# A change to a kernel

A Trainium2 kernel in raw Bass. Each change is traced through the code before it is run; then its result is given, and at the end why.

## The inputs

From the reference program:

~~~python
kernel_name = 'mk_seq_preln_d1_jaxref_r8_a2981b'
_drawn_inputs = setup_inputs
def setup_inputs(seed: int=0):
    np.random.seed(seed)
    _w = jnp.asarray
    def _L0_attn_setup():
        import jax, jax.numpy as jnp
        import numpy as np
        D_K, D_MODEL, NUM_HEADS = (64, 128, 16)
        def _xavier(key, shape):
            fan_in, fan_out = (shape[-2], shape[-1])
            limit = float(np.sqrt(6.0 / (fan_in + fan_out)))
            return jax.random.uniform(key, shape, jnp.float32, -limit, limit)
        key = jax.random.key(seed)
        kx, kq, kk, kv, ko = jax.random.split(key, 5)
        x = jax.random.normal(kx, (2, 256, D_MODEL), dtype=jnp.float32)
        w_q = _xavier(kq, (NUM_HEADS, D_MODEL, D_K))
        w_k = _xavier(kk, (NUM_HEADS, D_MODEL, D_K))
        w_v = _xavier(kv, (NUM_HEADS, D_MODEL, D_K))
        w_o = _xavier(ko, (NUM_HEADS * D_K, D_MODEL))
        return {'x': x, 'w_q': w_q, 'w_k': w_k, 'w_v': w_v, 'w_o': w_o}
    _L0_attn_in = _L0_attn_setup()
    def _L0_ffn_setup():
        import math
        import jax, jax.numpy as jnp
        import numpy as np
        B, S, D, F, E = (8, 256, 128, 512, 8)
        CAPACITY_FACTOR = 1.0
        key = jax.random.key(seed)
        k1, k2, k3, k4 = jax.random.split(key, 4)
        x = jax.random.normal(k1, (B, S, D), dtype=jnp.float32)
        Wr = jax.random.normal(k2, (D, E), dtype=jnp.float32) * (1.0 / math.sqrt(D))
        W1 = jax.random.normal(k3, (E, D, F), dtype=jnp.float32) * (1.0 / math.sqrt(D))
        W2 = jax.random.normal(k4, (E, F, D), dtype=jnp.float32) * (1.0 / math.sqrt(F))
        return {'x': x, 'Wr': Wr, 'W1': W1, 'W2': W2}
    _L0_ffn_in = _L0_ffn_setup()
    _d = {'L0_attn_x': _L0_attn_in['x'], 'L0_attn_w_q': _L0_attn_in['w_q'], 'L0_attn_w_k': _L0_attn_in['w_k'], 'L0_attn_w_v': _L0_attn_in['w_v'], 'L0_attn_w_o': _L0_attn_in['w_o'], 'L0_ffn_Wr': _L0_ffn_in['Wr'], 'L0_ffn_W1': _L0_ffn_in['W1'], 'L0_ffn_W2': _L0_ffn_in['W2']}
    _x0 = _d['L0_attn_x']
    _d['L0_attn_x'] = jax.random.normal(jax.random.fold_in(jax.random.key(seed), 1), (4, 1024, 128), dtype=_x0.dtype)
    del _x0
    return _d
def setup_inputs(seed=0):
    import zlib
    import numpy as np
    out = dict(_drawn_inputs(seed))
    spreads = {}
    factors = {}
    for name, (base, spread) in spreads.items():
        noise = np.random.default_rng([zlib.crc32(name.encode()), seed]).standard_normal(out[name].shape)
        drawn = base * np.exp(spread * noise) if base else spread * noise
        out[name] = jnp.asarray(drawn.astype(out[name].dtype))
    for name, factor in factors.items():
        out[name] = (out[name] * factor).astype(out[name].dtype)
    return out
~~~

## The kernel

This version passes the check below. Parts that the changes do not touch are left out, as marked.

~~~python
from contextlib import ExitStack
import concourse.bass as bass
from concourse import mybir
F32 = mybir.dt.float32
F32R = mybir.dt.float32r
I32 = mybir.dt.int32
U32 = mybir.dt.uint32
BF16 = mybir.dt.bfloat16
ALU = mybir.AluOpType
ACT = mybir.ActivationFunctionType
AX_X = mybir.AxisListType.X
P = 128
HALF = 512
EPS = 1e-5
OCTS = 4
def block_kernel(nc, x_in, w_q, w_k, w_v, w_o, w_r, w_1, w_2, out):
    B, S, D = x_in.shape
    H, _, DK = w_q.shape
    E, _, F = w_1.shape
# ... lines 20 to 22 left out
    KT = S // P
    HT = HALF // P
# ... lines 25 to 29 left out
    ST = CAP // P
    SCALE = 1.0 / float(DK) ** 0.5
    KC = DK + 1
# ... lines 33 to 40 left out
    W = D + 2
    slots_d = nc.dram_tensor("tokens_by_slot", (E * CAP, W), F32, kind="Internal").ap()
    out_rows = out.rearrange("b s d -> (b s) d")
    with ExitStack() as ctx:
        def sb(name, shape, dt=F32):
            return ctx.enter_context(nc.sbuf_tensor(name, shape, dt))
        def sem(name):
            return ctx.enter_context(nc.semaphore(name))
        x2 = sb("x2", [P, TT * W])[:, :].rearrange("p (t w) -> p t w", w=W)
        ring = sb("ring", [P, KT * S])
# ... lines 51 to 68 left out
        with ExitStack() as later:
            def sb_later(name, shape, dt=F32):
                return later.enter_context(nc.sbuf_tensor(name, shape, dt))
# ... lines 72 to 78 left out
        keysA = [[sb(f"keysA{i}{p}", [P, S], F32R) for p in range(2)] for i in range(2)]
        queriesA = [[sb(f"queriesA{i}{p}", [P, S], F32R) for p in range(2)] for i in range(2)]
        keysB = [[sb(f"keysB{i}{p}", [KC, S], F32R) for p in range(2)] for i in range(2)]
        queriesB = [[sb(f"queriesB{i}{p}", [KC, S], F32R) for p in range(2)] for i in range(2)]
        hT = sb("hT", [P, T])
        h2T = hT[:, 0:S]
        wst = [sb(f"wst{i}", [P, 6 * DK]) for i in range(2)]
        wo = [sb(f"wo{i}", [P, D]) for i in range(3)]
        h_high, h_low = (sb(n, [P, S], F32R) for n in ("h_high", "h_low"))
        w_high, w_low = ([sb(f"{n}{i}", [P, 4 * DK], F32R) for i in range(2)] for n in ("w_high", "w_low"))
        qk_high, qk_rest = ([sb(f"{n}{i}", [P, HALF], F32R) for i in range(2)] for n in ("qk_high", "qk_rest"))
        V = [sb(f"V{i}", [P, KT * P]) for i in range(2)]
        acc = [sb(f"acc{i}", [P, S]) for i in range(2)]
# ... lines 92 to 94 left out
        mxw = [sb(f"mxw{i}", [P, 2 * HT]) for i in range(2)]
        mxt = [sb(f"mxt{i}", [2 * HT, P], F32R) for i in range(2)]
        ones = sb("ones", [P, DK])
        XE = min(E, KT * S // (ST * W))
        def xe(e):
            at = (e % XE) * ST * W
            return ring[:, at:at + ST * W].rearrange("p (n w) -> p n w", w=W)
        def P_tile(kt, p):
            at = (2 * kt + p) * HALF
            return ring[:, at:at + HALF]
        def P_both(kt):
            return ring[:, kt * S:(kt + 1) * S]
        ps_w = ctx.enter_context(nc.psum_tensor("ps_w", [P, 2 * S], F32))
# ... lines 108 to 119 stand in the diff
        first_placed = [sem(f"first_placed{g}") for g in range(2)]
        x_loaded = [sem(f"x_loaded{b}") for b in range(B)]
        w_loaded = [sem(f"w_loaded{i}") for i in range(2)]
        wo_loaded = [sem(f"wo_loaded{i}") for i in range(3)]
# ... lines 124 to 138 left out
        qk_done = sem("qk_done")
# ... lines 140 to 146 left out
        m_done = [sem(f"m_done{p}") for p in range(2)]
        maxed = sem("maxed")
        c_turned = sem("c_turned")
        c_copied = sem("c_copied")
# ... lines 151 to 207 left out
        def turn_bank(b, g):
            return ps_s[g] if b == 0 else lent_turn
        def sums_bank(j, h):
            return lent_qk if (j, h) == (LAST, 0) else ps_s[2]
        end_heads = [[[lent_max, lent_turn]] * 2, [[lent_max, lent_turn], ps_s[0:2]]]
        end_sums = [lent_qk, ps_z]
        end_turns = [lent_qk, lent_max]
        centre_bank = [ps_s[0], ps_s[1], ps_s[2], ps_z]
# ... lines 216 to 225 stand in the diff
        CLEAR_FROM, CLEARED = 3, 2 * P
        LAST = PAIRS - 1
        def joint(j):
            return j < LAST - 1
# ... lines 230 to 250 left out
        def part_of(u):
            b, t0, nt = ROUTED[u]
            return slice(b * QT + t0, b * QT + t0 + nt)
# ... lines 254 to 262 left out
        def _(sp):
# ... lines 264 to 268 left out
            def load_weights(j, par):
                hp = j % HP
                view = wst[par][:, 0:4 * DK].rearrange("p (h t k) -> p h t k", h=2, t=2)
                if j == 0:
                    view = wst[par][:, 0:4 * DK].rearrange("p (t h k) -> p h t k", h=2, t=2)
                sp.dma_start(view[:, :, 0, :], wq_d[:, 2 * hp:2 * hp + 2, :]).then_inc(w_loaded[par], 16)
                sp.dma_start(view[:, :, 1, :], wk_d[:, 2 * hp:2 * hp + 2, :]).then_inc(w_loaded[par], 16)
                sp.dma_start(wst[par][:, 4 * DK:6 * DK].rearrange("p (h k) -> p h k", h=2),
# ... lines 277 to 282 left out
            load_weights(1, 1)
            load_wo(0)
            load_wo(1)
            load_tokens(2)
# ... lines 287 to 311 stand in the diff
                sp.dma_start(queriesB[0][1][0:DK, c].bitcast(F32),
                             first_rest_q[DK:P, c].bitcast(F32)).then_inc(first_placed[1], 16)
            def place(j, par, use):
                half, p = divmod(use, 2)
                c = slice(half * HALF, (half + 1) * HALF)
                s = use % 2
                upper_rows, lower_rows = slice(0, DK), slice(DK, P)
                hi, lo = (upper_rows, lower_rows) if p == 0 else (lower_rows, upper_rows)
                q, k = qk_high[s][0:DK, :].bitcast(F32), qk_high[s][DK:P, :].bitcast(F32)
                sp.wait_ge(qk_cast, 4 * (j - 1) + use + 1)
                if use < 3:
                    sp.dma_start(keysA[par][p][hi, c].bitcast(F32), k).then_inc(high_placed[s], 16)
                sp.dma_start(queriesA[par][p][hi, c].bitcast(F32), q).then_inc(high_placed[s], 16)
                sp.dma_start(queriesA[par][p][lo, c].bitcast(F32), q).then_inc(high_placed[s], 16)
                sp.dma_start(keysB[par][p][0:DK, c].bitcast(F32), k).then_inc(high_placed[s], 16)
                sp.wait_ge(qk_low, 4 * (j - 1) + use + 1)
                sp.dma_start(keysA[par][p][lo, c].bitcast(F32),
                             qk_rest[s][DK:P, :].bitcast(F32)).then_inc(low_placed[s], 16)
                sp.dma_start(queriesB[par][p][0:DK, c].bitcast(F32),
                             qk_rest[s][0:DK, :].bitcast(F32)).then_inc(low_placed[s], 16)
            def place_max(j, par, h):
                sp.wait_ge(c_copied, 2 * j + h + 1)
                for p in range(2):
                    sp.dma_start(queriesB[par][p][DK:KC, h * HALF:(h + 1) * HALF].bitcast(F32)
                                 .rearrange("o (t q) -> o t q", q=P),
                                 mxt[h][p * HT:(p + 1) * HT, :].bitcast(F32)).then_inc(c_placed, 16)
            def spread_sums(j):
                sp.wait_ge(recip_done, 4 * sums_no(j, 1))
                for h in range(2):
                    if j > 0:
                        sp.wait_ge(z_ready, 2 * (j - 1) + h + 1)
                    for p in range(2):
                        made = sums[p * DK + h * DK // 2:p * DK + (h + 1) * DK // 2, :]
                        for k in range(2):
                            sp.dma_start(by_sums[h][p * DK + k * DK // 2:p * DK + (k + 1) * DK // 2, :], made
                                         ).then_inc(spread[h], 16)
            def pair(j, par, b):
# ... lines 349 to 357 stand in the diff
                    load_weights(j + 2, par)
                if not last:
                    if not known(j, 0):
                        sp.wait_ge(scores_ready, 2 * UNITS * j)
                    for use in range(2 if known(j, 0) else 0, 4):
                        place(j + 1, nxt, use)
                if known(j, 0):
                    load_tokens(3)
                place_max(j, par, 1)
# ... lines 367 to 371 left out
                if not last:
                    place_max(j + 1, nxt, 0)
# ... lines 374 to 400 left out
        def _(pool):
# ... lines 402 to 409 left out
            for n in range(4):
                if n > 0:
                    pool.wait_ge(keys_filled, n)
                pool.memset(keysB[n // 2][n % 2][DK:KC, :].bitcast(F32), -1.0).then_inc(keys_filled, 1)
# ... lines 414 to 430 left out
                then(pool.tensor_tensor(y, y, t, ALU.mult))
                then(pool.tensor_tensor(t, moments[:, n, :, 0], y, ALU.mult))
                pool.tensor_scalar(t, t, -1.0, 0.0, ALU.mult, ALU.add).then_inc(root_ready, 1)
# ... lines 434 to 446 stand in the diff
                          channel_multiplier=1).then_inc(row_numbers, 1)
            def scatter(u, tiles):
                b, t0, nt = ROUTED[u]
# ... lines 450 to 458 left out
            def split_low_weights(j, par):
                pool.wait_ge(w_high_split, j - 1)
                pool.tensor_tensor(w_low[par][:, :], wst[par][:, 0:4 * DK], w_high[par][:, :].bitcast(F32),
                                   ALU.subtract).then_inc(w_low_split, 1)
            def split_low_tokens(b, g):
                pool.wait_ge(high_split, 2 * b + g + 1)
                c, at = slice(g * HALF, (g + 1) * HALF), b * S + g * HALF
                pool.tensor_tensor(h_low[:, c], hT[:, at:at + HALF], h_high[:, c].bitcast(F32),
                                   ALU.subtract).then_inc(low_split, 1)
# ... lines 468 to 509 left out
        def _(act):
            def copy_hT(b, g):
                n = 2 * b + g
                act.wait_ge(h_turned, n + 1)
                act.activation(hT[:, n * HALF:(n + 1) * HALF], turn_bank(b, g),
                               ACT.Copy).then_inc(hT_ready, 1)
            for g in range(2):
                copy_hT(0, g)
            def copy_h2T(b, g):
# ... lines 519 to 521 left out
                act.activation(h2T[:, g * HALF:(g + 1) * HALF], lent_turn, ACT.Copy).then_inc(h2T_ready, 1)
# ... lines 523 to 526 left out
            def normalise(n, b, g, tile, done):
# ... lines 528 to 531 left out
                ins.then_inc(done, 1)
# ... lines 533 to 537 left out
            def end_copy(h, k):
                at = (2 * h + k) * 2 * P
                act.wait_ge(end_turned, 2 * h + k + 1)
                act.activation(h2T[:, at:at + 2 * P], end_turns[k][:, 0:2 * P], ACT.Copy).then_inc(end_copied, 1)
            def copy_wr():
                act.wait_ge(wr_made, 1)
                act.activation(wr_c[:, :], lent_turn[:, 0:E], ACT.Copy).then_inc(wr_ready, 1)
            def clear_slots(n):
                act.wait_ge(blank_ready, 2)
# ... lines 547 to 556 stand in the diff
                if not (known(j, 1) and use < 2):
                    act.wait_ge(high_placed[s], (112 if s else 128) * (j - 1) + 64 * (use // 2))
                    act.wait_ge(qk_low, 4 * (j - 1) + use - 1)
                act.wait_ge(qk_done, 4 * j + use + 1)
                if use == 3:
                    act.activation(keysA[par][1][DK:P, HALF:S], bank[DK:P, :], ACT.Copy).then_inc(key_direct, 1)
                act.activation(qk_high[s][:, :], bank, ACT.Copy).then_inc(qk_cast, 1)
            def split_high_weights(j, par):
                act.wait_ge(w_loaded[par], 48 * (j // 2) + 48)
                act.activation(w_high[par][:, :], wst[par][:, 0:4 * DK], ACT.Copy).then_inc(w_high_split, 1)
            def split_high_tokens(b, g):
                act.wait_ge(hT_ready, 2 * b + g + 1)
                if b > 0:
                    act.wait_ge(qk_done, 4 * HP * b - 2 + 2 * g)
                c, at = slice(g * HALF, (g + 1) * HALF), b * S + g * HALF
                act.activation(h_high[:, c], hT[:, at:at + HALF], ACT.Copy).then_inc(high_split, 1)
            def copy_v(j, par, half, bank):
                act.wait_ge(v_done, 2 * j + half + 1)
                act.activation(V[par][:, half * HALF:(half + 1) * HALF], bank,
                               ACT.Copy).then_inc(v_copied, 1)
            def copy_max(j, h, bank):
                act.wait_ge(c_turned, 2 * j + h + 1)
                act.activation(mxt[h][:, :], bank[0:2 * HT, 0:P], ACT.Copy).then_inc(c_copied, 1)
            def copy_z(j, h):
# ... lines 581 to 583 left out
                act.activation(z[j % 2][h][:, :], ps_z[:, :], ACT.Copy).then_inc(z_copied, 1)
            def copy_sums_out(j, h):
# ... lines 586 to 588 left out
                elif (j, h) in ((LAST - 1, 1), (LAST, 0)):
                    act.wait_ge(z_ready, 2 * j + h)
                elif j > 0:
                    for g in range(2):
                        act.wait_ge(spread[g], 64 * j)
                act.activation(sums[:, :], sums_bank(j, h), ACT.Copy).then_inc(sums_copied, 1)
            def unit(j, oct, k):
# ... lines 596 to 601 left out
                act.activation(P_tile(kt, p), ps_s[k % 3][:, :], ACT.Exp, scale=SCALE).then_inc(exp_done, 1)
            def pair(j, par, b):
                nxt = 1 - par
                last = known(j, LAST)
                for oct in range(OCTS):
# ... lines 607 to 618 left out
                    elif oct < 2 and not last:
                        cast_qk(j + 1, nxt, 2 + oct)
# ... lines 621 to 624 left out
                    if oct in (0, 2) and not last:
                        copy_v(j + 1, nxt, oct // 2, lent_out)
                    if known(j, 0) and oct == 0:
                        cast_qk(1, 1, 2)
                    if oct == 1:
                        copy_max(j, 1, lent_max)
                    if oct == 3 and not last:
                        copy_max(j + 1, 0, lent_max)
# ... lines 633 to 644 left out
                    if early(j, 0) is not None and oct < 2:
                        first_norm(early(j, 0), oct)
                    if CLEAR_FROM <= j < CLEAR_FROM + E * CAP // CLEARED // OCTS:
                        clear_slots(OCTS * (j - CLEAR_FROM) + oct)
# ... lines 649 to 664 stand in the diff
            end_copy(0, 1)
            copy_z(LAST, 1)
            shares(B - 1)
            copy_sums_out(LAST, 1)
# ... lines 669 to 671 left out
            for e in range(E):
                act.wait_ge(w1_centred, e + 1)
                act.activation(w1_high[:, e * F:(e + 1) * F], centre_bank[e % 4], ACT.Copy).then_inc(w1_split, 1)
            def high_tokens(e):
# ... lines 676 to 678 left out
                act.activation(xeT_high[e % 2][:, :], ps_t[e % 2], ACT.Copy).then_inc(xeT_split, 1)
            ps_t = [lent_qk, lent_turn]
            high_tokens(0)
            for e in range(E):
                if e >= 2:
                    act.wait_ge(down_done, ST * (e - 1))
                for c in range(1, FC, 2):
                    act.wait_ge(up_done, e * FC + c + 1)
                    act.activation(rT[e % 2][:, c * HALF:(c + 1) * HALF], ps_s[1][:, :],
# ... lines 688 to 691 left out
        def _(dve):
# ... lines 693 to 724 left out
            def first_norm(g):
                for t in range(g * HT, (g + 1) * HT):
                    ins = dve.tensor_scalar(h_tok(0)[:, t, :], x_tile(0, t), moments[:, 0, t, 0:1],
                                            roots[:, 0, 1, t:t + 1], ALU.subtract, ALU.mult)
# ... lines 729 to 731 left out
            inverse_root(0, slice(0, QT))
# ... lines 733 to 742 left out
            def choose(u, bank):
# ... lines 744 to 748 left out
                then(dve.tensor_reduce(top, made, AX_X, ALU.max))
                dve.tensor_tensor(ex[:, t, :], made, wide(top, nt), ALU.subtract)
# ... lines 751 to 753 left out
                then(dve.tensor_reduce(first_e, marked, AX_X, ALU.min))
                dve.tensor_tensor(hot_of(u).rearrange("p (t e) -> p t e", e=E), marked, wide(first_e, nt),
                                  ALU.is_equal).then_inc(onehot_ready, 1)
            def add_totals(u):
                dve.wait_ge(onehot_ready, u + 1)
                with nc.allow_low_precision(reason="counts of at most eight tiles are exact"):
                    dve.tensor_reduce(totals[:, u, :], hot_of(u).rearrange("p (t e) -> p e t", e=E), AX_X,
                                      ALU.add).then_inc(totals_ready, 1)
            def find_slots(u, bank):
# ... lines 763 to 768 left out
                then(dve.tensor_reduce(rank, kept, AX_X, ALU.add))
# ... lines 770 to 774 left out
            def find_shares(u):
# ... lines 776 to 778 left out
                then(dve.tensor_reduce(total, ex[:, part_of(u), :], AX_X, ALU.add))
# ... lines 780 to 783 left out
            def low_qk(j, use):
                s = use % 2
                if not (j == 1 and use < 2):
                    dve.wait_ge(low_placed[s], 32 * (2 * (j - 1) + use // 2))
# ... lines 788 to 801 stand in the diff
                dve.reciprocal(sums[:, c], sums[:, c]).then_inc(recip_done, 1)
            def scale_z(j, h):
                if joint(j):
# ... lines 805 to 810 left out
            def add_out(j, h, bank):
                b = j // HP
                dve.wait_ge(wo_done, out_no(j, h))
                at = x_tiles(b, h * HT, HT)
                dve.tensor_tensor(at, bank.rearrange("p (t d) -> p t d", d=D), at, ALU.add).then_inc(wo_added, 1)
            def end_half(h):
# ... lines 817 to 821 left out
                for k in range(2):
                    tiles = range(h * HT + 2 * k, h * HT + 2 * k + 2)
                    dve.wait_ge(end_out, HT if h == 0 else tiles[-1] + 1)
                    for t in tiles:
                        c = slice((t - h * HT) * P, (t - h * HT + 1) * P)
# ... lines 827 to 830 left out
                    for t in tiles:
                        c = slice((t - h * HT) * P, (t - h * HT + 1) * P)
# ... lines 833 to 842 left out
            def end_root(h):
                n, c = 2 * B - 1, slice(h * HT, (h + 1) * HT)
# ... lines 845 to 849 left out
            def end_root_done(h):
                n, c = 2 * B - 1, slice(h * HT, (h + 1) * HT)
# ... lines 852 to 859 left out
            def pair(j, par, b):
                nxt = 1 - par
                first, last = known(j, 0), known(j, LAST)
                for oct in range(OCTS):
                    v = 8 * j + 6 + 2 * oct
                    h, qt = (1, 2) if oct == 0 else (0, 2 * oct - 2) if oct < 3 else (1, 0)
                    if not (last and oct >= 2):
                        vh, vqt = ((1, 1), (1, 3), (0, 1), (0, 3))[oct]
                        reduce_max(v - 1, vh, vqt, 1)
                        reduce_max(v - 1, vh, vqt, 0)
# ... lines 870 to 873 left out
                    if oct == 3 and known(j, LAST - 1):
                        recip(j, 0, 0)
                    if last and oct == 3:
# ... lines 877 to 883 stand in the diff
                        low_qk(j + 2, oct - 2)
                    if outputs(j, oct) is not None:
                        add_out(*outputs(j, oct), lent_out)
# ... lines 887 to 890 left out
                    if routed(j, "c") is not None and oct == 2:
                        choose(routed(j, "c"), lent_turn)
                        shift(routed(j, "c"))
                    if routed(j, "d") is not None and oct == 0:
                        find_slots(routed(j, "d"), lent_turn)
                    if not (last and oct >= 1):
                        if oct in (1, 3) and not (first and oct == 1):
                            dve.wait_ge(c_turned, 2 * j + (1 if oct == 1 else 2))
                        reduce_max(v, h, qt, 1)
                        reduce_max(v, h, qt, 0)
# ... lines 901 to 915 left out
                        add_totals(routed(j, "c"))
                    if routed(j, "d") is not None and oct == 0:
                        find_shares(routed(j, "d"))
# ... lines 919 to 931 stand in the diff
            choose(B - 1, lent_out)
            shift(B - 1)
            add_totals(B - 1)
# ... lines 935 to 943 left out
            ps_t = [lent_qk, lent_turn]
# ... lines 945 to 952 left out
            def low_tokens(e):
                dve.wait_ge(xeT_split, e + 1)
                dve.tensor_tensor(xeT_low[e % 2][:, :], ps_t[e % 2], xeT_high[e % 2][:, :].bitcast(F32),
                                  ALU.subtract).then_inc(xeT_ready, 1)
            for e in range(E):
                piece = slice(e * F, (e + 1) * F)
                dve.wait_ge(w1_split, e + 1)
                dve.tensor_tensor(w1_low[:, piece], centre_bank[e % 4], w1_high[:, piece].bitcast(F32),
                                  ALU.subtract).then_inc(w1_ready, 1)
            low_tokens(0)
            for e in range(E):
                if e >= 2:
                    dve.wait_ge(down_done, ST * (e - 1))
                for c in range(0, FC, 2):
                    dve.wait_ge(up_done, e * FC + c + 1)
                    dve.tensor_scalar(rT[e % 2][:, c * HALF:(c + 1) * HALF], ps_s[0][:, :], 0.0, None,
# ... lines 969 to 974 left out
        def _(pe):
            pe.wait_ge(consts, 3)
            pe.wait_ge(dve_consts, 4)
            def spin(times, bank=ps_z):
                for _ in range(times):
                    pe.matmul(bank[:, 0:P], ident[:, :], ident[:, :], start=True, stop=True)
            def turn_h(b, g):
                pe.wait_ge(h_ready, 2 * b + g + 1)
                for i in range(HT):
                    mm = pe.transpose(turn_bank(b, g)[:, i * P:(i + 1) * P], h_tok(b)[:, HT * g + i, :], ident[:, :])
                mm.then_inc(h_turned, 1)
            def project_qk(j, par, use, b):
                half, p = divmod(use, 2)
                w, c = slice(p * P, (p + 1) * P), slice(half * HALF, (half + 1) * HALF)
                bank = qk_bank(j, use)
                if known(j, 1):
                    pe.wait_ge(w_loaded[par], 48)
                    mm = pe.matmul(bank, wst[par][:, w], hT[:, c], start=True, stop=True)
                else:
# ... lines 994 to 997 left out
                    mm = pe.matmul(bank, w_high[par][:, w], h_high[:, c], start=False, stop=True)
                mm.then_inc(qk_done, 1)
            def project_v(j, par, half, b, bank):
                pe.wait_ge(w_loaded[par], 48 * (j // 2) + 48)
                for i in range(HT):
                    t = b * S + half * HALF + i * P
                    mm = pe.matmul(bank[:, i * P:(i + 1) * P], hT[:, t:t + P],
                                   wst[par][:, 4 * DK:6 * DK], start=True, stop=True)
                mm.then_inc(v_done, 1)
# ... lines 1007 to 1025 stand in the diff
                pe.wait_ge(key_direct, j)
            def later_highs_placed(j):
                pe.wait_ge(high_placed[1], 112 * j)
# ... lines 1029 to 1035 stand in the diff
                    for s in range(2):
                        pe.wait_ge(low_placed[s], 64 * j)
            def turn_max(j, h, bank):
                pe.wait_ge(maxed, 8 * (2 * j + h) + 8)
                pe.transpose(bank[0:2 * HT, 0:P], mxw[h][:, :], ident[:, :]).then_inc(c_turned, 1)
            def scores(j, par, oct, k):
# ... lines 1042 to 1044 left out
                if k == 0 and oct == 2 and j == 0:
                    pe.wait_ge(first_placed[1], 16 * 3)
# ... lines 1047 to 1053 left out
                c = slice(h * HALF, (h + 1) * HALF)
                t = slice(kt * P, (kt + 1) * P)
                pe.matmul(ps_s[k % 3][:, :], keysA[par][p][:, t], queriesA[par][p][:, c], start=True, stop=False)
                pe.matmul(ps_s[k % 3][:, :], keysB[par][p][:, t], queriesB[par][p][:, c], start=False,
                          stop=True).then_inc(scores_ready, 1)
            def values(j, par, oct):
# ... lines 1060 to 1067 stand in the diff
                    kt = 4 * (oct % 2) + i
                    pe.wait_ge(exp_done, 2 * UNITS * j + 8 * oct + 2 * i + 2)
                    for p in range(2):
                        mm = pe.matmul(ps_z[p * DK:(p + 1) * DK, :],
                                       V[par][:, kt * P + p * DK:kt * P + (p + 1) * DK], P_tile(kt, p),
                                       start=(kt == 0), stop=(kt == KT - 1))
                mm.then_inc(pv_done, 1)
            def sums_by_pe(j, h, tiles):
                for kt in tiles:
                    for p in range(2):
                        pe.matmul(sums_bank(j, h)[p * DK:(p + 1) * DK, :], ones[:, :], P_tile(kt, p),
                                  start=(kt == KT - LAST_BY_PE), stop=False)
            def softmax_sums(j, h, by_pe=0):
                bank = sums_bank(j, h)
                pe.wait_ge(summed, 7 * (2 * j + h) + 7 - by_pe)
                if joint(j):
                    for p in range(2):
                        for half in range(2):
                            at = p * DK + half * DK // 2
                            mm = pe.matmul(bank[at:at + DK // 2, :], ones[:, 0:DK // 2],
                                           acc[half][:, p * HALF:(p + 1) * HALF], start=True, stop=True)
                    mm.then_inc(sums_done, 1)
                    return
                for p in range(2):
                    mm = pe.matmul(bank[p * DK:(p + 1) * DK, :], ones[:, :], acc[h][:, p * HALF:(p + 1) * HALF],
                                   start=(by_pe == 0), stop=True)
                mm.then_inc(sums_done, 1)
            def project_out(j, h, bank):
# ... lines 1096 to 1099 left out
                for i in range(HT):
                    mm = pe.matmul(bank[:, i * P:(i + 1) * P], z[j % 2][h][:, i * P:(i + 1) * P], wo[j % 3][:, :],
                                   start=True, stop=True)
                mm.then_inc(wo_done, 1)
            def turn_h2(b, g):
                pe.wait_ge(wo_added, 2 * HP * (b + 1))
                pe.wait_ge(residual_ready, b + 1)
                for i in range(HT):
                    mm = pe.transpose(lent_turn[:, i * P:(i + 1) * P], x_tile(b, HT * g + i), ident[:, :])
                mm.then_inc(h2_turned, 1)
            def make_logits(u, bank, tiles):
# ... lines 1111 to 1118 left out
                for t in tiles:
                    mm = pe.matmul(bank[:, t * E:(t + 1) * E], h2T[:, (t0 + t) * P:(t0 + t + 1) * P], wr_c[:, :],
                                   start=True, stop=True)
                if tiles[-1] == nt - 1:
                    mm.then_inc(logits_done, 1)
            def end_turn_sums(h):
# ... lines 1125 to 1127 left out
                for i in range(HT):
                    mm = pe.transpose(end_sums[h][:, i * P:(i + 1) * P], sums[:, i * P:(i + 1) * P], ident[:, :])
                mm.then_inc(sums_turned, 1)
            def end_project(h, tiles):
                pe.wait_ge(wo_loaded[LAST % 3], 16 * (LAST // 3) + 16)
                pe.wait_ge(z_copied, 2 * LAST + h + 1)
                for i in tiles:
                    for p in range(2):
                        r = slice(p * DK, (p + 1) * DK)
                        mm = pe.matmul(end_heads[h][i // 2][p][:, i * P:(i + 1) * P], z[LAST % 2][h][r, i * P:(i + 1) * P], wo[LAST % 3][r, :],
                                       start=True, stop=True)
                    mm.then_inc(end_out, 1)
            def end_turn(h, k):
# ... lines 1141 to 1143 left out
                for i in range(2):
                    mm = pe.transpose(end_turns[k][:, i * P:(i + 1) * P],
                                      x_tile(B - 1, h * HT + 2 * k + i), ident[:, :])
                mm.then_inc(end_turned, 1)
            def count_ranks(u, bank):
# ... lines 1149 to 1154 left out
                for t in range(nt - 1):
                    one = hot_of(u)[:, t * E:(t + 1) * E].rearrange("p (o e) -> p o e", o=1)
                    mm = pe.matmul(made[:, t + 1:nt, :], ones_b[:, :], one.to_broadcast([P, nt - 1 - t, E]),
                                   start=False, stop=(u == 0 and t == nt - 2), skip_group_check=True)
                for w in range(u):
                    mm = pe.matmul(made, ones_b[:, :], totals[:, w:w + 1, :].to_broadcast([P, nt, E]),
                                   start=False, stop=(w == u - 1), skip_group_check=True)
                mm.then_inc(ranks_done, 1)
            def pair(j, par, b):
                nxt = 1 - par
                first, last = known(j, 0), known(j, LAST)
                next_b, second_b = (j + 1) // HP, (j + 2) // HP
                for oct in range(OCTS):
# ... lines 1168 to 1176 left out
                    if not last and oct < 2:
                        pe.wait_ge(maxed, all_out - 1)
                        project_qk(j + 1, nxt, 1 if first and oct == 0 else 2 + oct, next_b)
                    if oct >= 2 and not known(j, LAST - 1, LAST):
                        pe.wait_ge(maxed, all_out - 1)
# ... lines 1182 to 1185 left out
                    if c is not None and oct == 2:
                        pe.wait_ge(maxed, all_out - 1)
# ... lines 1188 to 1190 left out
                    if not (last and oct >= 2):
                        pe.wait_ge(maxed, all_out)
                    if not last and oct in (0, 2):
                        project_v(j + 1, nxt, oct // 2, next_b, lent_out)
# ... lines 1195 to 1202 left out
                    if known(j, B) and oct == 0:
                        pe.wait_ge(wr_loaded, 16)
                        pe.wait_ge(centre_ready, 1)
                        pe.matmul(lent_turn[:, 0:E], centre[:, :], wr[:, :], start=True, stop=True).then_inc(wr_made, 1)
                    if c is not None and oct == 2:
                        make_logits(c, lent_turn, range(HT, QT))
                    if routed(j, "d") is not None and oct == 0:
                        count_ranks(routed(j, "d"), lent_turn)
                    if oct == 1:
                        turn_max(j, 1, lent_max)
                    if not last and oct == 3:
                        turn_max(j + 1, 0, lent_max)
# ... lines 1215 to 1218 left out
                    if visits:
# ... lines 1220 to 1237 left out
                        if oct in (1, 3):
                            pe.wait_ge(c_copied, 2 * j + 2 + oct // 2)
# ... lines 1240 to 1243 left out
                    def visit(v, second):
                        if oct == 0:
                            max_scores(v, par, 1, 2 + second)
                        elif oct < 3:
                            max_scores(v, nxt, 0, 2 * oct - 2 + second)
                        else:
                            max_scores(v, nxt, 1, second)
# ... lines 1251 to 1260 left out
                    if visits:
                        visit(v + 1, 1)
            spin(16)
            for g in range(2):
# ... lines 1265 to 1291 stand in the diff
            make_logits(B - 1, lent_out, range(HT))
            sums_by_pe(LAST, 1, range(KT - LAST_BY_PE, KT))
            count_ranks(B - 1, lent_out)
            softmax_sums(LAST, 1, LAST_BY_PE)
# ... lines 1296 to 1312 left out
            ps_t = [lent_qk, lent_turn]
            def turn_tokens(e):
# ... lines 1315 to 1317 left out
                for i in range(ST):
                    mm = pe.transpose(ps_t[e % 2][:, i * P:(i + 1) * P], xe(e)[:, i, 0:D], ident[:, :])
                mm.then_inc(xe_turned, 1)
            def down(e):
                for st in range(ST):
# ... lines 1323 to 1325 left out
                    for c in range(FC):
                        if st == 0:
                            pe.wait_ge(relu_done[c % 2], FC // 2 * e + c // 2 + 1)
                        mm = pe.matmul(down_bank(st),
                                       rT[e % 2][:, c * HALF + st * P:c * HALF + (st + 1) * P],
                                       w2_sb[:, (c * E + e) * D:(c * E + e + 1) * D], start=(c == 0), stop=(c == FC - 1))
                    mm.then_inc(down_done, 1)
# ... lines 1333 to 1335 left out
            for e in range(E):
                pe.wait_ge(xeT_ready, e + 1)
                for c in range(FC):
# ... lines 1339 to 1341 left out
                    w = slice(e * F + c * P, e * F + (c + 1) * P)
                    pe.matmul(ps_s[n % 2][:, :], w1_low[:, w], xeT_high[e % 2][:, :], start=True, stop=False)
                    pe.matmul(ps_s[n % 2][:, :], w1_high[:, w], xeT_low[e % 2][:, :], start=False, stop=False)
                    pe.matmul(ps_s[n % 2][:, :], w1_high[:, w], xeT_high[e % 2][:, :], start=False,
# ... lines 1346 to 1366 left out
~~~

## The check

Each version is built for the chip and then run in the instruction-level simulator with its race detector on. The run must end, and the outputs must be finite and agree with the reference within bounds. A version can fail by a data race, a semaphore race, a deadlock, NaN or inf, wrong values, a read of memory that it has not written, or a refusal by the build. The simulator fills memory that was never written with NaN and refuses most reads of bytes that still belong to an earlier tile.

## Change 1, to the kernel above

~~~diff
--- before.py
+++ after.py
@@ -108,12 +108,12 @@
         ps_m = [ctx.enter_context(nc.psum_tensor(f"ps_m{i}", [P, S], F32)) for i in range(2)]
         ps_s = [ps_w[:, i * HALF:(i + 1) * HALF] for i in range(3)]
         ps_z = ps_w[:, 3 * HALF:4 * HALF]
-        ps_v = [[m[:, :] for m in ps_m], [ps_w[:, 0:S], ps_w[:, S:2 * S]]]
         lent_qk, lent_turn = ps_m[1][:, 0:HALF], ps_m[1][:, HALF:S]
         lent_out, lent_max = ps_m[0][:, 0:HALF], ps_m[0][:, HALF:S]
         x_first = sem("x_first")
         keys_filled = sem("keys_filled")
         first_cast = sem("first_cast")
+        first_cast_by_dve = sem("first_cast_by_dve")
         first_copied = sem("first_copied")
         first_key_low = sem("first_key_low")
         first_low = sem("first_low")
@@ -216,10 +216,10 @@
         def down_bank(st):
             return [ps_z, lent_out][st % 2][:, 0:P]
         def qk_bank(j, use):
-            return {(1, 0): ps_s[1], (1, 2): lent_turn}.get((j, use), lent_qk)
-        first_k = [ps_m[0][:, g * HALF:(g + 1) * HALF] for g in range(2)]
-        first_q = [ps_m[1][:, 0:HALF], ps_z]
-        first_keys = ring[:, 0:S]
+            return {(1, 0): ps_s[2], (1, 2): lent_turn}.get((j, use), lent_qk)
+        first_k = [ps_s[g] for g in range(2)]
+        first_q = [ps_s[2], ps_z]
+        first_keys, first_queries = (ring[:, k * S:(k + 1) * S] for k in range(2))
         first_rest_k, first_rest_q = (a[:, :].bitcast(F32R) for a in acc)
         block = ctx.enter_context(nc.Block())
         LAST_BY_PE = 2
@@ -287,25 +287,25 @@
             load_wo(2)
             def place_first():
                 own = [slice(0, DK), slice(DK, P)]
-                sp.wait_ge(first_cast, 4)
+                sp.wait_ge(first_cast, 3)
+                sp.wait_ge(first_cast_by_dve, 3)
                 for p in range(2):
                     sp.dma_start(keysB[0][p][0:DK, :].bitcast(F32),
                                  keysA[0][p][own[p], :].bitcast(F32)).then_inc(first_placed[0], 16)
                 for g in range(2):
                     c = slice(g * HALF, (g + 1) * HALF)
-                    sp.wait_ge(first_cast, 6 + 2 * g)
+                    sp.wait_ge(first_cast, (3, 5)[g])
                     for p in range(2):
                         sp.dma_start(queriesA[0][p][own[1 - p], c].bitcast(F32),
                                      queriesA[0][p][own[p], c].bitcast(F32)).then_inc(first_placed[g], 16)
-                    if g == 0:
-                        sp.wait_ge(first_low, 2)
-                        sp.dma_start(queriesB[0][1][0:DK, c].bitcast(F32),
-                                     first_rest_q[own[1], c].bitcast(F32)).then_inc(first_placed[g], 16)
-                        sp.wait_ge(first_key_low, 4)
-                        for p in range(2):
-                            sp.dma_start(keysA[0][p][own[1 - p], :].bitcast(F32),
-                                         first_rest_k[own[p], :].bitcast(F32)).then_inc(first_placed[0], 16)
-                        place_max(0, 0, 0)
+                sp.wait_ge(first_key_low, 4)
+                for p in range(2):
+                    sp.dma_start(keysA[0][p][own[1 - p], :].bitcast(F32),
+                                 first_rest_k[own[p], :].bitcast(F32)).then_inc(first_placed[0], 16)
+                sp.wait_ge(first_low, 2)
+                sp.dma_start(queriesB[0][1][0:DK, 0:HALF].bitcast(F32),
+                             first_rest_q[own[1], 0:HALF].bitcast(F32)).then_inc(first_placed[0], 16)
+                place_max(0, 0, 0)
             def place_first_rest():
                 c = slice(HALF, S)
                 sp.wait_ge(first_low, 4)
@@ -349,9 +349,9 @@
                 nxt = 1 - par
                 last = known(j, LAST)
                 if known(j, 0):
-                    for use in range(2):
-                        place(1, nxt, use)
+                    place(1, nxt, 0)
                     place_first_rest()
+                    place(1, nxt, 1)
                     sp.dma_start(wr[:, :], w_r).then_inc(wr_loaded, 16)
                 if not known(j, LAST - 1, LAST):
                     sp.wait_ge(v_done, 2 * j + 2)
@@ -434,13 +434,19 @@
             def residual(b):
                 pool.wait_ge(h_ready, 2 * b + 2)
                 pool.tensor_tensor(x_tiles(b), x_tiles(b), h_tok(b), ALU.add).then_inc(residual_ready, 1)
+            def first_remainders(copied, to, copies, high, c, done, count):
+                pool.wait_ge(first_copied, copied)
+                for p, r in enumerate((slice(0, DK), slice(DK, P))):
+                    pool.tensor_tensor(to[p][r, c], copies[r, c], high[0][p][r, c].bitcast(F32),
+                                       ALU.subtract).then_inc(done, 1)
+                    pool.wait_ge(done, count + p + 1)
+            halves = [slice(g * HALF, (g + 1) * HALF) for g in range(2)]
+            pool.wait_ge(first_cast_by_dve, 3)
             for g in range(2):
-                pool.wait_ge(first_copied, g + 1)
-                c = slice(g * HALF, (g + 1) * HALF)
-                for p, r in enumerate((slice(0, DK), slice(DK, P))):
-                    pool.tensor_tensor(first_rest_k[r, c], first_keys[r, c], keysA[0][p][r, c].bitcast(F32),
-                                       ALU.subtract).then_inc(first_key_low, 1)
-                    pool.wait_ge(first_key_low, 2 * g + p + 1)
+                first_remainders(g + 1, [first_rest_k] * 2, first_keys, keysA, halves[g], first_key_low, 2 * g)
+            for g in range(2):
+                first_remainders(g + 3, [queriesB[0][0], first_rest_q], first_queries, queriesA, halves[g],
+                                 first_low, 2 * g)
             residual(0)
             def number_rows():
                 pool.iota(x2[:, :, W - 1].bitcast(I32), pattern=[[P, TT]], base=0,
@@ -547,10 +553,13 @@
                 act.dma_start(slots_d[n * CLEARED:(n + 1) * CLEARED, :].rearrange("(p n) w -> p n w", p=P),
                               blank[:, :].rearrange("p (o w) -> p o w", o=1).to_broadcast([P, CLEARED // P, W])
                               ).then_inc(slots_cleared, 16)
-            def cast_first(done, bank, to, c):
+            def cast_first(done, bank, to, c, heads):
                 act.wait_ge(qk_done, done)
-                for p, r in enumerate((slice(0, DK), slice(DK, P))):
+                for p in heads:
+                    r = slice(p * DK, (p + 1) * DK)
                     act.activation(to[0][p][r, c], bank[r, :], ACT.Copy).then_inc(first_cast, 1)
+            def copy_first(to, bank):
+                act.activation(to, bank, ACT.Copy).then_inc(first_copied, 1)
             def cast_qk(j, par, use):
                 s = use % 2
                 bank = qk_bank(j, use)
@@ -649,16 +658,19 @@
                     if routed(j, "c") is not None and oct == 3:
                         shares(routed(j, "c"))
             first_half, second_half = slice(0, HALF), slice(HALF, S)
-            cast_first(1, first_k[0], keysA, first_half)
-            cast_first(2, first_k[1], keysA, second_half)
-            cast_first(3, first_q[0], queriesA, first_half)
-            for g in range(2):
-                act.activation(first_keys[:, g * HALF:(g + 1) * HALF], first_k[g], ACT.Copy).then_inc(first_copied, 1)
-            cast_first(4, first_q[1], queriesA, second_half)
-            copy_max(0, 0, ps_s[0])
-            copy_v(0, 0, 0, ps_s[2])
+            cast_first(1, first_q[0], queriesA, first_half, [0])
+            cast_first(2, first_k[0], keysA, first_half, [0])
+            cast_first(3, first_k[1], keysA, second_half, [0])
+            act.wait_ge(first_cast_by_dve, 3)
+            copy_first(first_keys[:, first_half], first_k[0])
+            copy_first(first_keys[:, second_half], first_k[1])
+            copy_first(first_queries[:, first_half], first_q[0])
+            cast_first(4, first_q[1], queriesA, second_half, range(2))
+            copy_first(first_queries[:, second_half], first_q[1])
+            copy_v(0, 0, 0, ps_s[0])
+            copy_v(0, 0, 1, ps_s[1])
             cast_qk(1, 1, 0)
-            copy_v(0, 0, 1, ps_s[0])
+            copy_max(0, 0, ps_z)
             in_order(act, pair)
             act.wait_ge(logits_done, B - 1)
             end_copy(0, 0)
@@ -788,14 +800,12 @@
                 dve.wait_ge(qk_cast, 4 * (j - 1) + use + 1)
                 dve.tensor_tensor(qk_rest[s][:, :], qk_bank(j, use), qk_high[s][:, :].bitcast(F32),
                                   ALU.subtract).then_inc(qk_low, 1)
-            def low_first(cast, bank, high, rest, c):
-                for p, r in enumerate((slice(0, DK), slice(DK, P))):
-                    dve.wait_ge(first_cast, cast + p + 1)
-                    dve.tensor_tensor(rest[p][r, c], bank[r, :], high[0][p][r, c].bitcast(F32),
-                                      ALU.subtract).then_inc(first_low, 1)
-            def reduce_max(v, h, qt, p, banks=0):
+            def cast_first(done, bank, to, c):
+                dve.wait_ge(qk_done, done)
+                dve.tensor_copy(to[0][1][DK:P, c], bank[DK:P, :]).then_inc(first_cast_by_dve, 1)
+            def reduce_max(v, h, qt, p):
                 dve.wait_ge(m_done[p], v + 1)
-                dve.tensor_reduce(mxw[h][:, p * HT + qt:p * HT + qt + 1], ps_v[banks][p], AX_X, ALU.max).then_inc(maxed, 1)
+                dve.tensor_reduce(mxw[h][:, p * HT + qt:p * HT + qt + 1], ps_m[p][:, :], AX_X, ALU.max).then_inc(maxed, 1)
             def recip(j, h, quarter):
                 c = slice(quarter * P, (quarter + 1) * P)
                 dve.wait_ge(sums_copied, sums_no(j, h))
@@ -877,7 +887,6 @@
                         end_half(0)
                     if first and oct == 0:
                         low_qk(1, 1)
-                        low_first(6, first_q[1], queriesA, [queriesB[0][0], first_rest_q], slice(HALF, S))
                     if oct < 2 and not last:
                         low_qk(j + 1, 2 + oct)
                     if oct >= 2 and not known(j, LAST - 1, LAST):
@@ -919,13 +928,14 @@
                     if known(j, 2) and oct == 1:
                         dve.tensor_scalar(centre[:, :], ident[:, :], -1.0 / D, None, ALU.add).then_inc(centre_ready, 1)
             first_half, second_half = slice(0, HALF), slice(HALF, S)
-            low_first(4, first_q[0], queriesA, [queriesB[0][0], first_rest_q], first_half)
-            for v in range(4):
+            cast_first(1, first_q[0], queriesA, first_half)
+            cast_first(2, first_k[0], keysA, first_half)
+            cast_first(3, first_k[1], keysA, second_half)
+            for v in range(5):
+                if v == 4:
+                    low_qk(1, 0)
                 for p in (1, 0):
-                    reduce_max(v, 0, v, p, 1 - v % 2)
-            for p in (1, 0):
-                reduce_max(4, 1, 0, p)
-            low_qk(1, 0)
+                    reduce_max(v, v // HT, v % HT, p)
             in_order(dve, pair)
             end_root(0)
             end_root_done(0)
@@ -1007,19 +1017,24 @@
             def project_first(w, c, bank):
                 pe.wait_ge(w_loaded[0], 48)
                 pe.matmul(bank, wst[0][:, w], hT[:, c], start=True, stop=True).then_inc(qk_done, 1)
-            def max_scores(v, par, h, qt, banks=0):
+            def max_scores(v, par, h, qt):
                 at = h * HALF + qt * P
-                if v >= 4:
-                    pe.wait_ge(maxed, 2 * v)
-                elif v >= 2:
-                    pe.wait_ge(maxed, 2 * (v - 1))
+                pe.wait_ge(maxed, 2 * v)
                 for kh in range(2):
                     for p in (1, 0):
                         r = slice(p * DK, (p + 1) * DK)
-                        mm = pe.matmul(ps_v[banks][p][:, kh * HALF:(kh + 1) * HALF], queriesA[par][p][r, at:at + P],
+                        mm = pe.matmul(ps_m[p][:, kh * HALF:(kh + 1) * HALF], queriesA[par][p][r, at:at + P],
                                        keysA[par][p][r, kh * HALF:(kh + 1) * HALF], start=True, stop=True)
                         if kh == 1:
                             mm.then_inc(m_done[p], 1)
+            def first_visit(v, p):
+                at, r = v * P, slice(p * DK, (p + 1) * DK)
+                if v > 0:
+                    pe.wait_ge(maxed, 2 * v - p)
+                for kh in range(2):
+                    mm = pe.matmul(ps_m[p][:, kh * HALF:(kh + 1) * HALF], queriesA[0][p][r, at:at + P],
+                                   keysA[0][p][r, kh * HALF:(kh + 1) * HALF], start=True, stop=True)
+                mm.then_inc(m_done[p], 1)
             def highs_placed(j):
                 pe.wait_ge(high_placed[0], 128 * j)
                 pe.wait_ge(high_placed[1], 112 * j - 48)
@@ -1029,7 +1044,7 @@
             def operands_placed(j):
                 if j == 0:
                     pe.wait_ge(first_placed[0], 16 * 7)
-                    pe.wait_ge(first_low, 2)
+                    pe.wait_ge(first_low, 4)
                     pe.wait_ge(qk_low, 1)
                     pe.wait_ge(keys_filled, 4)
                 else:
@@ -1060,8 +1075,6 @@
                 h = oct // 2
                 if oct == 0:
                     pe.wait_ge(v_copied, 2 * j + 2)
-                if oct == 0 and j == 0:
-                    pe.wait_ge(first_low, 4)
                 if oct % 2 == 0 and not (known(j, 0) and oct == 0):
                     pe.wait_ge(z_copied, 2 * j + h)
                 for i in range(4):
@@ -1265,27 +1278,34 @@
                 turn_h(0, g)
             first_half, second_half = slice(0, HALF), slice(HALF, S)
             pe.wait_ge(hT_ready, 1)
+            project_first(slice(0, P), first_half, first_q[0])
             project_first(slice(P, 2 * P), first_half, first_k[0])
             pe.wait_ge(hT_ready, 2)
             project_first(slice(P, 2 * P), second_half, first_k[1])
-            project_first(slice(0, P), first_half, first_q[0])
-            pe.wait_ge(first_cast, 6)
-            max_scores(0, 0, 0, 0, 1)
-            pe.wait_ge(first_low, 2)
+            project_first(slice(0, P), second_half, first_q[1])
+            pe.wait_ge(first_cast_by_dve, 3)
+            first_visit(0, 1)
+            pe.wait_ge(first_cast, 3)
+            first_visit(0, 0)
+            first_visit(1, 1)
+            first_visit(1, 0)
+            pe.wait_ge(first_copied, 1)
+            project_v(0, 0, 0, 0, ps_s[0])
+            first_visit(2, 1)
+            first_visit(2, 0)
             pe.wait_ge(first_copied, 2)
-            max_scores(1, 0, 0, 1)
-            for v in range(2, 4):
-                max_scores(v, 0, 0, v, 1 - v % 2)
-            pe.wait_ge(maxed, 6)
-            project_first(slice(0, P), second_half, first_q[1])
-            project_v(0, 0, 0, 0, ps_s[2])
-            turn_max(0, 0, ps_s[0])
-            pe.wait_ge(first_cast, 8)
-            max_scores(4, 0, 1, 0)
+            project_v(0, 0, 1, 0, ps_s[1])
+            first_visit(3, 1)
+            first_visit(3, 0)
+            pe.wait_ge(first_copied, 3)
             project_qk(1, 1, 0, 0)
-            pe.wait_ge(c_copied, 1)
-            project_v(0, 0, 1, 0, ps_s[0])
-            max_scores(5, 0, 1, 1)
+            pe.wait_ge(first_cast, 5)
+            first_visit(4, 1)
+            first_visit(4, 0)
+            pe.wait_ge(first_copied, 4)
+            turn_max(0, 0, ps_z)
+            first_visit(5, 1)
+            first_visit(5, 0)
             pe.wait_ge(v_copied, 2)
             in_order(pe, pair)
             pe.wait_ge(wo_added, 2 * LAST)
~~~

### Trace

1. The hunks, in order.
- Tables: `ps_v` goes, and `first_cast_by_dve` comes.
- Banks: `qk_bank(1,0)` becomes `ps_s[2]`, `first_k` is `ps_s[0..1]`, `first_q` is `ps_s[2], ps_z`, and `first_queries` is `ring[:, S:2S]`.
- SP: new thresholds and a new order in `place_first`; in pair 0, `place(1, nxt, 1)` moves behind `place_first_rest`.
- Pool: takes over the query remainders (`first_low`) and keeps the key ones.
- ACT: casts only head 0 of q0, k0 and k1, adds two query copies, and moves `copy_max(0,0)` to `ps_z`.
- DVE: casts head 1, loses `low_first`, and `reduce_max` always reads `ps_m`.
- PE: new `first_visit`, a new start sequence, `first_low` 4 in `operands_placed`, and the same wait dropped from `values`.

2. Start banks. `ps_w` is 2048 fp32, so `ps_s[0..2]` and `ps_z` are four banks, and `ps_m` holds four more. `turn_h` uses `ps_s[0]` and `ps_s[1]`. PE waits `hT_ready` 1, then writes q0 to `ps_s[2]` (unused so far) and k0 to `ps_s[0]` (already copied out). After `hT_ready` 2 it writes k1 to `ps_s[1]` and q1 to `ps_z`, where only PE's own `spin` wrote. `qk_done` runs 1 q0, 2 k0, 3 k1, 4 q1. Both `cast_first` versions use those numbers with the matching banks.

3. Can ACT and DVE collide on one bank? ACT reads rows 0:64 and DVE rows 64:128 of the same bank. The Trainium skill, on PSUM, says collisions are per bank and 32-partition quadrant and that different quadrants run clean. Quadrants 0,1 and 2,3 do not meet. The full-bank `copy_first` calls come after `act.wait_ge(first_cast_by_dve, 3)`. Closed.

4. Semaphore totals. `first_cast` is q0, k0, k1 = 3, then two heads of q1 = 5. SP waits 3, then `(3, 5)[g]`. Queries of g=0 need q0 head 0 (first_cast 1) and head 1 (DVE 1), and both are covered. `first_placed[0]`: keysB 2, queriesA 2, key remainders 2, query remainder 1 = 7, matching `16 * 7`. `first_placed[1]`: 2 plus 1 from `place_first_rest` = 3, matching. `first_copied` is k0 1, k1 2, q0 3, q1 4.

5. Pool remainders. Keys g=0 wait `first_copied` 1; g=1 waits 2. ACT's head-0 casts precede those copies in its strict FIFO, and the DVE heads are covered by the wait for 3. Queries wait 3 and 4; the q1 casts of both heads precede copy 4. Outputs are `queriesB[0][0]` rows 0:64 and `first_rest_q` rows 64:128, with inputs on the same partitions, all SBUF, which is legal for Pool. `first_low` now has a single incrementer, reaching 1..4 with a wait after each. SP takes `first_rest_q` first half at `first_low` 2 and the second half at 4.

6. Is `ring` overwritten too soon by the exponentials? `P_tile(0, p)` is `ring[0:S]` and `P_tile(1, p)` is `ring[S:2S]`. `operands_placed(0)` waits `first_placed[0]` 112 (behind `first_key_low` 4) and `first_low` 4, so scores, and exp after them, follow the last Pool read. The same wait covers both halves of `queriesB[0][0]`. The call inside `scores` is in lines left out. `h_tok` is also defined out of sight, so its relation to `ring[S:2S]` cannot be read; the pair-0 exponentials fill the whole ring with no printed wait on `residual`, so nothing shown indicates an overlap.

7. The visits. `first_visit(0,1)` reads DVE's head-1 rows after `first_cast_by_dve` 3; `(0,0)` follows `first_cast` 3. DVE reduces p=1 then p=0. `first_visit(1,1)` waits `maxed` 1 (v0 p1 done), `(1,0)` waits 2. Middle: `(3,1)` waits 5, `(3,0)` 6. Last: `(5,1)` waits 9, `(5,0)` 10, and DVE's loop of five ends at 10. While PE writes `ps_m[1]`, DVE may read only `ps_m[0]`, in other banks. Visit 4 reads columns 512:640 of q1 after `first_cast` 5; DVE uses `reduce_max(4, 1, 0)`. Visit 5 is reduced in pair 0 by `reduce_max(v - 1, vh, vqt, ...)` with v=6 and (1,1), column 640. Matches.

8. Reuse of `ps_s`. `project_v` half 0 into `ps_s[0]` waits `first_copied` 1 and half 1 into `ps_s[1]` waits 2; DVE's reads ended at its count 3. `project_qk(1,1,0,0)` into `ps_s[2]` waits 3. Its readers are `cast_qk` and `low_qk(1,0)`; first scores wait `qk_low` 1 and PE waits `v_copied` 2. All three banks are free then.

9. Reuse of `ps_z`, the place where a wait was removed. The old `values` wait on `first_low` 4 protected DVE's read of q1 in `ps_z`. DVE no longer reads it. `turn_max(0,0,ps_z)` waits `first_copied` 4, which follows ACT's cast and copy. Does `values` then overwrite the turned maxima before `copy_max` has read them? `values` waits `exp_done` 2, and those Exp instructions stand behind `copy_max` on ACT, whose queue the Trainium skill on TensorE calls strict FIFO. In addition `place_max(0,0,0)` waits `c_copied` 1 and supplies row DK of `queriesB` for the scores. Closed. `turn_max` itself needs `maxed` 8, meaning visits 0..3, all of half 0.

10. A cycle? DVE pauses at `low_qk(1,0)` with `maxed` 8, needing `qk_cast` 1. ACT must first pass both `copy_v`, which need `v_done` 2, then `qk_done` 5. PE gives these after visits needing only `maxed` 6. Visit 4 needs 8, available; `turn_max` needs 8; visit 5 waits for DVE's v4, which follows `low_qk`. ACT's last start wait is `c_turned` 1, which PE reaches before visit 5. Pool needs only ACT and DVE counts. SP in pair 0: `place(1,nxt,0)` needs `qk_low` 1, `place_first_rest` `first_low` 4, then the third needs `qk_low` 2; scores of oct 0 do not need the later ones. Moving the rest earlier only helps oct 2. No cycle.

11. Numbers and operands. DVE `tensor_copy` takes fp32 PSUM into F32R SBUF, 4-byte, same partitions. Does it round as ACT's Copy does? The Trainium skill does not say; the remainder is taken against whatever was stored, as an F32R output is written elsewhere by DVE `tensor_tensor`. A precision loss is possible but not shown. Printed calls no longer pass `banks` or use `ps_v`.

12. Weighing: the riskiest new access is `turn_max` and then `values` in `ps_z`. It closes by `pe.wait_ge(first_copied, 4)` and the `exp_done` wait behind ACT's in-order `copy_max`. The remaining doubt is F32R rounding on DVE and unseen aliases of the ring. A pass is forecast.

Verdict before the run: it passes the check (chance of passing: 83 in 100).

### Result

The version passed the check.

## Why change 1 passed

A near version failed with a data race:

~~~text
PsumBankConflict: PSUM bank conflict (core 0): Activation READ(ps_w) and the earlier DVE READ(ps_w) both use PSUM bank 0, partitions 64-95, and nothing orders them: the earlier instruction is DVE instruction #43 and engine Activation is only synchronized with DVE instructions through #39.
Prior Instruction I-7861 : DVE TensorCopy wait:S[qk_done]>=2 out=[dt.float32r@keysA01_set+65536:[[1024, 64], [1, 512]]] in=[dt.float32@ps_w_set+131072:[[2048, 64], [1, 512]]]  update:S[first_cast_by_dve]++1
[cut]
~~~

From that version to this one:

~~~diff
--- before.py
+++ after.py
@@ -662,4 +662,5 @@
             cast_first(2, first_k[0], keysA, first_half, [0])
             cast_first(3, first_k[1], keysA, second_half, [0])
+            act.wait_ge(first_cast_by_dve, 3)
             copy_first(first_keys[:, first_half], first_k[0])
             copy_first(first_keys[:, second_half], first_k[1])
~~~

`copy_first(first_keys[:, first_half], first_k[0])` is the easiest place to break. It reads all 128 partitions of `ps_s[0]`, bank 0 of `ps_w`, while DVE's `cast_first(2, first_k[0], keysA, first_half)` may still be reading rows 64 to 127 of that bank. The split casts are safe without mutual order, since ACT reads rows 0 to 63 and DVE rows 64 to 127, which are different quadrants. The full-height copies are not.

The deciding rule is stated by the message and by the Trainium skill's PSUM page: two engines in one bank and 32-partition quadrant must be ordered, two reads included. `act.wait_ge(first_cast_by_dve, 3)` supplies that order before all the `copy_first` calls. DVE increments the semaphore once per cast, for q0, k0 and k1.

The near version lacks only this wait. Its message names an Activation read of bank 0, partitions 64-95, against DVE #43, the `TensorCopy` that waits `qk_done` 2; that is the k0 cast. The Activation instruction is not printed, but it is likely the first `copy_first`. Pool's own `pool.wait_ge(first_cast_by_dve, 3)` and PE's equal wait do not hold ACT back.

In `ps_z`, `first_copied` 4 before `turn_max` keeps q1 until ACT has read it, and `exp_done`, behind ACT's in-order `copy_max`, keeps the turned maxima until `values` writes.

The trace in hindsight. The forecast was right. Step 3 decided it: it separated the half-height casts from the full-bank copies and named the very wait that the near version lacks. Steps 9 and 10 close the reuse of `ps_z` and the start order; the counts recompute, with `maxed` 6 enough for `project_qk` and 8 reached before `low_qk(1, 0)`. Step 6 leaned on left-out lines for `h_tok` and for the call of `operands_placed`. The pass settles, for this check only, the open doubts on ring aliases and on DVE's F32R cast: no race was reported and the values stayed within bounds. Rounding on the chip was not run.

To carry over. When a PSUM bank's readers are split by partition between two engines, check each later full-height read of that bank for a wait on the other engine's partial read, because two reads in one bank and quadrant also conflict.
